# A change to a kernel

A Trainium2 kernel in raw Bass. Each change is traced through the code before it is run; then its result is given, and at the end why.

## The inputs

The reference program's inputs, by name, type and shape:

~~~text
x: float32 [6250, 256]
src: int32 [106250]
dst: int32 [106250]
edge_type_8: int32 [106250]
L0_gnn_w0: float32 [256, 256]
L0_gnn_w1: float32 [256, 256]
L1_gnn_W: float32 [8, 256, 256]
L1_gnn_attn_src: float32 [8, 32]
L1_gnn_attn_dst: float32 [8, 32]
~~~

## The kernel

This version passes the check below. Parts that the changes do not touch are left out, as marked.

~~~python
from contextlib import ExitStack
import concourse.bass as bass
from concourse import mybir
P = 128
F32 = mybir.dt.float32
BF16 = mybir.dt.bfloat16
I32 = mybir.dt.int32
ALU = mybir.AluOpType
ACT = mybir.ActivationFunctionType
X = mybir.AxisListType.X
BIG = 1.0e30
NO_NODE = 8191.0
# ... lines 13 to 15 left out
def graph_layers(nc, x, xT, src, dst, etype, w0, w1, W, WT, attn_src, attn_dst, out):
    N, D = x.shape
    E = src.shape[0]
    R = W.shape[0]
    H, HD = attn_src.shape
    DC = D // P
    NT = -(-N // P) + 1
    NT += NT % 2
    NP_ = NT * P
    ET = -(-E // P)
    TAIL = E - (ET - 1) * P
    B = P // H
    NB = -(-(ET + NT - 2) // B)
    STEPS = B * NB
    BLK = -(-STEPS // P)
    KP = BLK * P
    FULL = (ET - 1) // P
    REST = (ET - 1) - FULL * P
    RH = R * H
    AW = D + H
    KW = 2 * P + 2
    SLOTS = B + 1
    assert D == H * HD and B * H == P
    BK = NT // 2
    SPAN = 2 * P
    KR = BLK * P
    FULLR = E // KR
    PP = 4
    TB = PP * BLK
    NBT = -(-(-(-E // KR)) // PP)
    HC = P // 2
# ... lines 47 to 53 stand in the diff
    def dram(name, shape, dt):
# ... lines 55 to 61 stand in the diff
    feat_d = dram("feat_d", [3, KP * P], BF16)
    last_d = dram("last_d", [1 + KP], F32)
    first_d = dram("first_d", [KP + 1], F32)
    whole_d = dram("whole_d", [2, KP], F32)
    level_d = dram("level_d", [KP // B, 2 * H * SLOTS], F32)
    with ExitStack() as ctx:
        def sb(name, shape, dt):
            return ctx.enter_context(nc.sbuf_tensor(name, shape, dt))
        def sem(name):
            return ctx.enter_context(nc.semaphore(name))
        nodes = sb("nodes", [P, NT * AW], F32)
        RW = 25600
        region = sb("region", [P, RW], F32)
        ZW = 4864 + NT * RH
        edge_z = sb("edge_z", [P, ZW], F32)
        type_t = sb("type_t", [P, KP], F32)
        local_t = sb("local_t", [P, KP], F32)
        idx_t = sb("idx_t", [P, KP], I32)
        ident = sb("ident", [P, P], F32)
        iota_row = sb("iota_row", [P, P], F32)
        iota_n = sb("iota_n", [P, SPAN], F32)
        nfeat = sb("nfeat", [P, P], BF16)
        pick = sb("pick", [P, H * SLOTS], F32)
        ones = sb("ones", [P, 1], F32)
        part = sb("part", [P, 1], F32)
        minus_half = sb("minus_half", [P, 2], F32)
        iota8 = sb("iota8", [P, R], F32)
        tile_row = sb("tile_row", [1, KP], I32)
        bucket_row = sb("bucket_row", [1, KR], I32)
        wab = sb("wab", [P, DC, 2 * RH], F32)
        ps = ctx.enter_context(nc.psum_tensor("ps", [P, 8, 512], F32))
        def view(base, at, *shape):
            n = 1
            for s in shape:
                n *= s
            v = base[:, at:at + n]
            names = "abcd"[:len(shape)]
            if len(shape) > 1:
                v = v.rearrange(f"p ({' '.join(names)}) -> p {' '.join(names)}",
                                **{k: s for k, s in zip(names, shape)})
            return v
        GA = 13312
        src_i = view(region, 0, KR).bitcast(I32)
        dst_i = view(region, KR, KR).bitcast(I32)
        loc_i = view(region, 2 * KR, KR).bitcast(I32)
        bt = view(region, 3 * KR, KR)
        v_row = view(region, 4 * KR, KR)
        q_row = view(region, 5 * KR, KR)
        count = [view(region, (6 + n) * KR, KR) for n in range(2)]
        place = [view(region, (8 + n) * KR, KR) for n in range(3)]
# ... lines 112 to 115 left out
        cnt, cols_f, cols_to, col_at, col_128, new_f, wins_to, base, start = [view(region, o + BK * n, BK) for n in range(9)]; o += 9 * BK
        cols_i = view(region, o, BK).bitcast(I32); o += BK
        ends_i = view(region, o, 2, BK).bitcast(I32); o += 2 * BK
        ends_f = view(region, o, 2, BK); o += 2 * BK
        wd = view(region, o, 2, BK); o += 2 * BK
        col_of = view(region, o, BLK, BK); o += BLK * BK
        assert o <= GA and P // PP == 8 * PP
        it_i = view(region, 8 * KR, KR).bitcast(I32)
        S_c = [view(region, COLS * n, COLS) for n in range(2)]
        halves = [view(region, 2 * KR + 2 * HC * n, 2, HC) for n in range(2)]
        q_i = view(region, 9 * KR, KR).bitcast(I32)
        w_f = view(region, 10 * KR, KR)
        masks = [view(region, GA + KR // 2 * t, KR // 2).bitcast(BF16) for t in range(BK)]
        iota_c = view(region, RW - COLS, COLS)
# ... lines 130 to 155 stand in the diff
        step_f = view(region, o, BLK, 4 * P); o += BLK * 4 * P
        firsts = view(region, o, KP); o += KP
        cmp = view(region, o, KP); o += KP
        step_local = view(region, o, BLK, P); o += BLK * P
        assert o <= GA
        o = 0
        dm = view(region, o, BLK, P + 1); o += BLK * (P + 1)
        valid = view(region, o, BLK, P); o += BLK * P
        kl_rows = view(region, o, BLK, KW); o += BLK * KW
# ... lines 165 to 230 left out
        fore = view(edge_z, o, H, SLOTS); o += H * SLOTS
        back = view(edge_z, o, H * SLOTS + 1); o += H * SLOTS + 1
        picked = [view(edge_z, o + H * SLOTS * n, H * SLOTS) for n in range(2)]; o += 2 * H * SLOTS
        hm = view(edge_z, o, 1); o += 1
        inits = view(edge_z, o, 2); o += 2
        top = view(edge_z, o, H); o += H
        drop = view(edge_z, o, H); o += H
        factor = view(edge_z, o, H); o += H
        fm = view(edge_z, o, H); o += H
        x1_back = [view(edge_z, o + 2 * D * h, 2, D) for h in range(2)]; o += 4 * D
        assert o <= 4864
        o = 0
# ... lines 243 to 267 stand in the diff
        feat_in = [sem(f"feat_in{h}") for h in range(2)]
        kl_in = [sem(f"kl_in{h}") for h in range(2)]
        links_in = [sem(f"links_in{h}") for h in range(2)]
        x1_in = [sem(f"x1_in{h}") for h in range(2)]
        stored = [sem(f"stored{h}") for h in range(2)]
        h_stored = [sem(f"h_stored{h}") for h in range(2)]
        gath = [[sem(f"gath{s}{q}") for q in range(4)] for s in range(4)]
        block = ctx.enter_context(nc.Block())
        ds = bass.ds
        ITN = NT // 2
        assert NT % 2 == 0
        SU = {}
        PS = {"wab": 1, "counts": 2, "v": 3, "wide": 3, "q": 8, "bucket": 9}
        IN = {"wab": 1, "v": 3, "wide": 7, "q": 9, "w_f": 10, "bucket": 12, "cells": 12}
        def in_pairs(eng, first, end, body):
            with eng.Fori(0, (end - first) // 2) as i:
                for n in range(first, first + 2):
                    body(2 * i + n, n % 2, i + n // 2)
            if (end - first) % 2:
                body(end - 1, (end - 1) % 2, (end - 1) // 2)
        def read_tiles(eng, row, at, n):
            regs = [eng.alloc_register(f"tile{k}_{nc.next_id()}") for k in range(n)]
            eng.load(regs, row[0:1, ds(at, n)])
            return [eng.snap(r, min_val=0, max_val=NT - 1) for r in regs]
# ... lines 292 to 298 stand in the diff
            for i in range(-1, NB + 1):
                body(i, i % 4, i // 4)
        def on_scalar(k):
            return k % 4 == 0
        def window_ready(eng, k):
            if on_scalar(k):
                eng.wait_ge(win_a, k // 4 + 1)
            else:
                eng.wait_ge(win_v, k - k // 4)
# ... lines 308 to 310 left out
        def _(v):
            n = [0]
            def do(ins):
                n[0] += 1
                ins.then_inc(setup, 1)
                v.wait_ge(setup, n[0])
            v.memset(src_i, NT * P).then_inc(pads_set, 1)
            v.memset(dst_i, 0).then_inc(pads_set, 1)
            v.memset(minus_half[:, :], -0.5).then_inc(pads_set, 1)
            v.wait_ge(iotas, 2)
# ... lines 321 to 350 left out
            v.tensor_copy(bt, loc_i).then_inc(bt_made, 1)
            v.wait_ge(bt_made, 1)
            for t in range(MASKED):
                v.tensor_scalar(masks[t], bt, float(t), 0.0, ALU.is_equal, ALU.add,
                                accum_out=cnt[:, t:t + 1]).then_inc(masked, 1)
# ... lines 356 to 358 left out
            v.scalar_tensor_tensor(out=v_row, in0=v_row, scalar=1.0, in1=count[0], op0=ALU.add,
                                   op1=ALU.mult).then_inc(v_made, 1)
            v.wait_ge(v_made, 1)
            v.wait_ge(sort_ps, PS["counts"])
# ... lines 363 to 368 left out
            do(v.tensor_tensor(col_at, cols_to, cols_f, ALU.subtract))
            do(v.tensor_scalar(col_128, col_at, float(P), None, ALU.mult))
            do(v.tensor_tensor(ends_i[:, 0, :], first_p, col_128, ALU.add))
            do(v.scalar_tensor_tensor(out=ends_i[:, 1, :], in0=past_p, scalar=float(HC - 1), in1=col_128,
                                      op0=ALU.add, op1=ALU.add))
            do(v.tensor_scalar(ends_i, ends_i, 6, None, ALU.logical_shift_right))
            do(v.tensor_copy(ends_f, ends_i))
            do(v.tensor_tensor(new_f, ends_f[:, 1, :], ends_f[:, 0, :], ALU.subtract))
            do(v.tensor_tensor_scan(wins_to, each, new_f, 0.0, ALU.mult, ALU.add))
            do(v.tensor_tensor(wd[:, 0, :], wins_to, new_f, ALU.subtract))
            do(v.tensor_tensor(base, ends_f[:, 0, :], wd[:, 0, :], ALU.subtract))
# ... lines 380 to 386 stand in the diff
            def put(t):
                v.wait_ge(scans, t + 1)
                if t >= 3:
# ... lines 390 to 403 stand in the diff
            do(v.tensor_reduce(goes_f, jumps, X, ALU.add))
            do(v.tensor_scalar(goes_i, goes_f, part[:, 0:1], None, ALU.add))
            do(v.tensor_scalar(col_i, goes_i, 1, None, ALU.logical_shift_right))
            do(v.tensor_scalar(odd_i, goes_i, 1, None, ALU.bitwise_and))
            do(v.tensor_copy(goes_col, col_i))
            SU["goes"] = n[0]
            do(v.tensor_copy(sides[:, 1, :], odd_i))
            do(v.tensor_scalar(sides[:, 0, :], sides[:, 1, :], -1.0, 1.0, ALU.mult, ALU.add))
            v.wait_ge(sort_in, IN["q"])
            v.tensor_scalar(w_i, q_i, 6, None, ALU.logical_shift_right).then_inc(wp_made, 1)
            v.tensor_scalar(p_i, q_i, HC - 1, None, ALU.bitwise_and).then_inc(wp_made, 1)
            v.wait_ge(wp_made, 2)
            v.wait_ge(sort_in, IN["v"])
# ... lines 417 to 422 stand in the diff
            def windows_of(k):
                if k >= 4:
                    v.wait_ge(moved, k - 3)
                v.tensor_tensor(win[k % 4], iota_row[:, 0:WW].unsqueeze(1).to_broadcast([P, TB, WW]),
                                w_i[:, TB * k:TB * k + TB].unsqueeze(2).to_broadcast([P, TB, WW]),
                                ALU.is_equal).then_inc(win_v, 1)
            def halves_of(k):
                v.wait_ge(moved, k + 1)
                if k >= 2:
                    v.wait_ge(o_ps, k - 1)
                v.tensor_tensor(halves[k % 2][0:WW, :, :], ps[0:WW, 2 + k % 2, 0:HC].unsqueeze(1).to_broadcast([WW, 2, HC]),
                                sides[0:WW, :, k].unsqueeze(2).to_broadcast([WW, 2, HC]), ALU.mult).then_inc(halves_made, 1)
# ... lines 435 to 447 left out
            for h in range(2):
                v.wait_ge(sort_in, IN["cells"] + h + 1)
                v.tensor_scalar(y_idx[:, h * OH:(h + 1) * OH], cells_i[:, h * OH:(h + 1) * OH], 9, None,
                                ALU.logical_shift_right).then_inc(y_ready, 1)
# ... lines 452 to 547 left out
            def whole_steps():
                v.wait_ge(firsts_io, 16 * 3)
                do(v.tensor_tensor(kl_rows[:, :, P + 1], kl_rows[:, :, KW - 1], kl_rows[:, :, P], ALU.mult))
                SU["kl"] = n[0]
            def link_rows():
                NBX = KP // B
                v.wait_ge(links_io, 16 * 4)
                v.memset(links_x, 0.0).then_inc(links_made, 1)
                v.wait_ge(links_made, 1)
                v.tensor_copy(links_x[0:NBX, 0, :, 1:SLOTS],
                              links_c[0:NBX, 0, :].unsqueeze(1).to_broadcast([NBX, H, B])).then_inc(links_made, 1)
                v.tensor_copy(links_x[0:NBX, 1, :, 0:B],
# ... lines 560 to 566 stand in the diff
                    v.wait_ge(segs0, k + 1)
                    if k:
                        v.wait_ge(added0, k)
                    into = sums0[:, ds(bucket[u] * (2 * D), 2 * D)]
                    v.tensor_tensor(into, ps[:, u, :], into, ALU.add).then_inc(added0, 1)
            for g in range(NG):
                if g % 4 == 0:
                    some = min(16, COLS - 4 * g)
                    v.load(bucket_regs[0:some], bucket_row[0:1, 4 * g:4 * g + some])
                    bucket = [v.snap(r, min_val=0, max_val=BK - 1) for r in bucket_regs[0:some]]
# ... lines 577 to 667 left out
            def add_sums(b, q, tile):
                for u in range(4):
                    at = B * b + 4 * q + u
# ... lines 671 to 784 left out
            def residual_sums(it, par, turns):
# ... lines 786 to 803 left out
                for h in range(2):
                    v.wait_ge(stats_made, 2 * (ITN + it) + h + 1)
                    v.sem_inc(stats_seen, 1)
                    v.bn_aggr(moments[par][:, h, :], stats[h][:, :]).then_inc(aggr_made, 1)
                v.wait_ge(aggr_made, 2 * (ITN + it) + 2)
                v.tensor_scalar(veps[par][:, :], moments[par][:, :, 1], LN_EPS, None, ALU.add).then_inc(veps_made, 1)
# ... lines 810 to 813 left out
        def _(sp):
            sp.wait_ge(pads_set, 2)
            for a, arr in ((src_i, src), (dst_i, dst)):
                sp.dma_start(a[0:FULLR, :], arr[0:FULLR * KR].rearrange("(p e) -> p e", e=KR)).then_inc(edges_in, 16)
                sp.dma_start(a[FULLR:FULLR + 1, 0:E - FULLR * KR],
                             arr[FULLR * KR:E].rearrange("(p e) -> p e", p=1)).then_inc(edges_in, 16)
            for a, att in enumerate((attn_src, attn_dst)):
                sp.dma_start(acol[:, a, :], att.rearrange("h d -> (h d)").rearrange("(c p) -> p c", p=P),
                             allow_slow_non_contiguous=True).then_inc(acol_in, 16)
            sp.dma_start(w_nat, W.rearrange("r (c p) f -> p r c f", p=P)).then_inc(w_in, 16)
            for a, w in enumerate((w1, w0)):
                sp.dma_start(w01[:, :, a * D:(a + 1) * D], w.rearrange("(c p) n -> p c n", p=P)).then_inc(w_in, 16)
            def load_chunk(it):
                if it >= 2:
                    sp.wait_ge(y_ps, 2 * (it - 1))
                some = min(2 * P, N - 2 * it * P)
                sp.dma_start(x_t[it % 2][:, :, 0:some], xT[:, 2 * it * P:2 * it * P + some]
                             .rearrange("(c p) n -> p c n", p=P)).then_inc(xt_in[it % 2], 16)
            load_chunk(0)
            load_chunk(1)
# ... lines 834 to 842 stand in the diff
                             arr[0:FULL * P * P].rearrange("(b p e) -> p b e", p=P, e=P)).then_inc(edges_in, 16)
                sp.dma_start(rows_i[0:REST, a, FULL, :],
                             arr[FULL * P * P:(ET - 1) * P].rearrange("(p e) -> p e", e=P)).then_inc(edges_in, 16)
                sp.dma_start(rows_i[REST:REST + 1, a, FULL, 0:TAIL],
                             arr[(ET - 1) * P:E].rearrange("(p e) -> p e", p=1)).then_inc(edges_in, 16)
            sp.wait_ge(setup, SU["rows"])
            sp.dma_start(edge_rows_d.rearrange("(b p) n -> p b n", p=P), rows_f).then_inc(rows_stored, 16)
            sp.wait_ge(setup, SU["tiles"])
            sp.dma_start(step_tile_d.rearrange("(b p) -> p b", p=P), j_i[:, 0:BLK],
                         allow_slow_non_contiguous=True).then_inc(steps_stored, 16)
            sp.wait_ge(steps_stored, 16)
            sp.dma_start(tile_row[:, :], step_tile_d.rearrange("(a k) -> a k", a=1)).then_inc(steps_stored, 16)
            sp.wait_ge(setup, SU["lasts"])
            sp.dma_start(last_d[0:1].rearrange("(a n) -> a n", a=1), dm[0:1, 0, 0:1]).then_inc(lasts_io, 16)
            sp.dma_start(last_d[1:1 + KP].rearrange("(b p) -> p b", p=P), dm[:, :, P],
                         allow_slow_non_contiguous=True).then_inc(lasts_io, 16)
            sp.wait_ge(lasts_io, 32)
            sp.dma_start(dm[:, :, 0], last_d[0:KP].rearrange("(b p) -> p b", p=P),
                         allow_slow_non_contiguous=True).then_inc(lasts_io, 16)
            sp.wait_ge(setup, SU["feats"])
            for a in range(3):
                sp.dma_start(feat_d[a, :].rearrange("(b p e) -> p b e", p=P, e=P), feats[a]).then_inc(feat_kept, 16)
            sp.wait_ge(setup, SU["firsts_kept"])
            sp.dma_start(first_d[KP:KP + 1].rearrange("(a n) -> a n", a=1), dm[0:1, 0, 0:1]).then_inc(firsts_io, 16)
            sp.dma_start(first_d[0:KP].rearrange("(b p) -> p b", p=P), kl_rows[:, :, 0],
                         allow_slow_non_contiguous=True).then_inc(firsts_io, 16)
            sp.wait_ge(firsts_io, 32)
# ... lines 870 to 911 left out
            def load_steps(b, par):
                sp.wait_ge(st_ps, 4 * b + 4)
                sp.dma_start(feat[par][0:3, :], feat_d[:, ds(B * P * b, B * P)]).then_inc(feat_in[par], 16)
                sp.wait_ge(peaked, b + 1)
# ... lines 916 to 919 left out
            def load_x1(it, par):
                sp.wait_ge(sum_made, it + 1)
                sp.dma_start(x1_back[par], x1_d[ds(2 * it * P, 2 * P), :]
                             .rearrange("(t p) n -> p t n", p=P)).then_inc(x1_in[par], 16)
            def store_out(it):
                for h in range(2):
                    sp.wait_ge(fin_made, 2 * it + h + 5)
# ... lines 927 to 931 left out
                store_out(it - 2)
            in_pairs(sp, 2, ITN, last_pair)
            store_out(ITN - 2)
            sp.wait_ge(fin_made, NT - 2 + 5)
            sp.dma_start(out[(NT - 2) * P:N, :], fin[0][0:N - (NT - 2) * P, :]).then_inc(stored[0], 16)
            sp.wait_ge(stored[0], 16 * ((NT - 2) // 2 + 2))
            sp.wait_ge(stored[1], 16 * ((NT - 2) // 2 + 1))
        @block.gpsimd
        def _(g):
# ... lines 941 to 951 stand in the diff
                g.tensor_tensor(at[k % 3], at[k % 3], v_col[:, TB * k:TB * k + TB].unsqueeze(2).to_broadcast([P, TB, HC]),
                                ALU.mult).then_inc(at_filled, 1)
            node_bound = g.snap(g.to_reg(NP_ - 1))
            row_bound = g.snap(g.to_reg(NP_ * R - 1))
            def gather_columns(c):
                if c >= RING:
                    g.wait_ge(segs0, 4 * (c - RING) + 4)
                g.sem_inc(pool_turns, 1)
                for u in range(4):
# ... lines 961 to 967 stand in the diff
                for b in range(BLK):
                    g.indirect_dma_start(step_f[:, b, :], None, edge_rows_d,
                                         bass.IndirectOffsetOnAxis(ap=i_i[:, b:b + 1], axis=0),
                                         bounds_check=KP - 1, oob_is_err=True).then_inc(step_rows, 16)
            for h in range(2):
                g.wait_ge(y_stored[h], 16 * ((ITN + 1 - h) // 2))
            g.wait_ge(y_ready, 1)
            for c in range(NG):
                if 4 * c <= OH < 4 * c + 4:
                    g.wait_ge(y_ready, 2)
# ... lines 978 to 980 left out
            def inverse_deviation(it, par):
                g.wait_ge(veps_made, it + 1)
                g.tensor_tensor(rstd[par][:, :], veps[par][:, :], minus_half[:, :], ALU.pow).then_inc(rstd_made, 1)
            in_pairs(g, 0, ITN, lambda it, par, turns: inverse_deviation(it, par))
            for h in range(2):
                g.wait_ge(h_stored[h], 16 * (ITN + 1))
            ha_rows = ha_d.rearrange("n (r w) -> (n r) w", w=AW)
            def gather(b, s):
                for q in range(4):
                    g.wait_ge(segs, B * b + 4 * q + 4)
                    g.sem_inc(pool_turns, 1)
                    for u in range(4):
                        k = 4 * q + u
                        g.indirect_dma_start(rows[s][:, k, :], None, ha_rows,
                                             bass.IndirectOffsetOnAxis(ap=idx_t[:, B * b + k:B * b + k + 1], axis=0),
                                             bounds_check=row_bound, oob_is_err=True).then_inc(gath[s][q], 16)
# ... lines 997 to 999 left out
            def finish(it, par, turns):
                g.wait_ge(veps_made, ITN + it + 1)
                g.tensor_tensor(rstd[par][:, :], veps[par][:, :], minus_half[:, :], ALU.pow).then_inc(rstd_made, 1)
            in_pairs(g, 0, ITN, finish)
        @block.scalar
        def _(a):
            a.wait_ge(setup, SU["iotas"])
            a.wait_ge(bt_made, 1)
            for t in range(MASKED, BK):
                k = t - MASKED
                if k >= 2:
                    a.wait_ge(counted, k - 1)
                a.activation(place[1 + k % 2], bt, ACT.Abs, bias=iota_row[:, t:t + 1], scale=-1.0).then_inc(s_near, 1)
                a.wait_ge(s_near, k + 1)
                a.activation(masks[t], place[1 + k % 2], ACT.Relu, bias=ones[:, 0:1], scale=-1.0,
                             accum_out=cnt[:, t:t + 1]).then_inc(counted, 1)
            a.wait_ge(sort_ps, PS["wab"])
            wps = ps[:, 6, 0:DC * 2 * RH].rearrange("p (c r a h) -> p c r a h", c=DC, r=R, a=2)
            for c in range(DC):
                a.copy(wab[:, c, 0:RH].rearrange("p (r h) -> p r h", r=R), wps[:, c, :, 0, :])
                last = a.copy(wab[:, c, RH:2 * RH].rearrange("p (h r) -> p r h", r=R), wps[:, c, :, 1, :])
            last.then_inc(sort_in, 1)
            def by_blocks(row):
                return row.rearrange("p (t b) -> p b t", b=BLK)
            a.wait_ge(sort_ps, PS["v"])
            for n, blocks in enumerate((slice(0, 4), slice(4, BLK))):
                a.copy(by_blocks(v_col)[:, blocks, :],
                       ps[:, 2 + n, 0:(blocks.stop - blocks.start) * P].rearrange("p (b t) -> p b t", t=P)).then_inc(sort_in, 1)
            for n in range(4):
# ... lines 1029 to 1043 stand in the diff
                       ps[:, 6 + n, 0:(blocks.stop - blocks.start) * P].rearrange("p (b t) -> p b t", t=P)).then_inc(sort_in, 1)
            a.wait_ge(wp_made, 2)
            a.copy(w_f, w_i).then_inc(sort_in, 1)
            a.wait_ge(sort_in, IN["w_f"])
            def windows_of(k):
                if k >= 4:
                    a.wait_ge(moved, k - 3)
                to = win[k % 4]
                for j in range(TB):
                    last = a.activation(to[:, j, :], iota_row[:, 0:WW], ACT.Abs, bias=w_f[:, TB * k + j:TB * k + j + 1],
                                        scale=-1.0)
                last.then_inc(s_near, 1)
                a.wait_ge(s_near, BK - MASKED + k // 4 + 1 + max(k - 2, 0))
                a.activation(to, to, ACT.Relu, bias=ones[:, 0:1], scale=-1.0).then_inc(win_a, 1)
            def columns_of(k):
                if k >= 2:
                    a.wait_ge(o_ps, k - 1)
                a.activation(S_c[k % 2], iota_c, ACT.Abs, bias=goes_col[:, k:k + 1], scale=-1.0).then_inc(s_near, 1)
                a.wait_ge(s_near, BK - MASKED + k + 1 + (k + 6) // 4)
                a.activation(S_c[k % 2], S_c[k % 2], ACT.Relu, bias=ones[:, 0:1], scale=-1.0).then_inc(s_made, 1)
            a.wait_ge(setup, SU["goes"])
            windows_of(0)
            for k in range(NBT):
# ... lines 1067 to 1069 left out
                if k == 2:
                    a.wait_ge(sort_ps, PS["bucket"])
# ... lines 1072 to 1187 left out
        def _(t):
            t.wait_ge(setup, SU["blk"])
            t.wait_ge(w_in, 48)
            for fc in range(DC):
                for r in range(R):
                    for c in range(DC):
                        mm = t.matmul(ps[:, 6, fc * 2 * RH + r * 2 * H:fc * 2 * RH + (r + 1) * 2 * H],
                                      lhsT=w_nat[:, r, c, fc * P:(fc + 1) * P], rhs=blk[:, c, :],
                                      start=(c == 0), stop=(c == DC - 1))
            mm.then_inc(sort_ps, 1)
            t.wait_ge(masked, MASKED)
            t.wait_ge(counted, BK - MASKED)
            for n, lhsT in enumerate((earlier, batch_first, batch_past, ones[:, 0:1].to_broadcast([P, P]))):
                mm = t.matmul(ps[:, 7, BK * n:BK * n + BK], lhsT=lhsT, rhs=cnt, start=True, stop=True)
            mm.then_inc(sort_ps, 1)
            def turn_rows(row, bank):
                for b in range(BLK):
                    mm = t.transpose(ps[:, bank + b // 4, (b % 4) * P:(b % 4) * P + P], row[:, b * P:b * P + P], ident[:, :])
                return mm
            t.wait_ge(v_made, 1)
            turn_rows(v_row, 2).then_inc(sort_ps, 1)
            t.wait_ge(setup, SU["wd"])
            t.wait_ge(sort_in, IN["wab"])
            for n in range(4):
                for k in range(8 * n, 8 * n + 8):
                    mm = t.matmul(ps[:, 4 + n, 2 * BK * (k - 8 * n):2 * BK * (k - 8 * n) + 2 * BK],
# ... lines 1214 to 1229 stand in the diff
            def move(k):
                t.wait_ge(at_filled, k + 1)
                window_ready(t, k)
                if k >= 2:
                    t.wait_ge(halves_made, k - 1)
                else:
                    t.wait_ge(sort_in, IN["v"])
                for j in range(TB):
                    mm = t.matmul(ps[0:WW, 2 + k % 2, 0:HC], lhsT=win[k % 4][:, j, :], rhs=at[k % 3][:, j, :],
                                  start=(j == 0), stop=(j == TB - 1))
                mm.then_inc(moved, 1)
            def settle(k):
                t.wait_ge(halves_made, k + 1)
                t.wait_ge(s_made, k + 1)
                for h in range(2):
                    mm = t.matmul(ps[:, 4 + h, 0:OH], lhsT=halves[k % 2][0:WW, :, :].rearrange("p s n -> p (s n)"),
                                  rhs=S_c[k % 2][0:WW, h * OH:(h + 1) * OH], start=(k == 0), stop=(k == NBT - 1))
                mm.then_inc(o_ps, 1)
            for k in range(NBT):
# ... lines 1249 to 1255 stand in the diff
                    mm.then_inc(sort_ps, 1)
                if k:
                    settle(k - 1)
# ... lines 1259 to 1272 stand in the diff
                for b in range(BLK):
                    mm = t.matmul(ps[:, 4 + b // 4, (b % 4) * P:(b % 4) * P + P], lhsT=cf[:, b:b + 1].to_broadcast([P, P]),
                                  rhs=ident[:, :], start=True, stop=True)
                mm.then_inc(firsts_made, 1)
            def turn_tables(b):
                t.wait_ge(setup, SU["local"])
                if b >= 2:
                    t.wait_ge(tables_out, b - 1)
                    t.wait_ge(local_out, b - 1)
                for n in range(2):
                    t.transpose(ps[:, 4 + b % 2, n * P:n * P + P], step_f[:, b, (n + 2) * P:(n + 3) * P], ident[:, :])
                t.transpose(ps[:, 6 + b % 2, 0:P], step_local[:, b, :], ident[:, :]).then_inc(tables_ps, 1)
# ... lines 1285 to 1290 left out
            t.sem_inc(xt_ps, 2)
            t.wait_ge(wT_in, 16)
            t.wait_ge(tables_out, BLK)
            t.wait_ge(local_out, BLK)
            t.wait_ge(steps_stored, 32)
            t.wait_ge(added0, COLS)
            def turn_nodes(it, par):
                t.wait_ge(xn_made, 2 * it + 6)
                t.wait_ge(xts_made, it + 1)
                for h in range(2):
                    for c in range(DC):
                        mm = t.transpose(ps[:, 2, (h * DC + c) * P:(h * DC + c + 1) * P],
                                         xn[par][:, h, c * P:(c + 1) * P], ident[:, :])
                mm.then_inc(xt_ps, 1)
            def tables(it, par):
                t.wait_ge(xts_made, it + 2)
                for h in range(2):
                    tile = 2 * it + h
                    for q in range(4):
                        t.wait_ge(h_copied, 4 * tile + q + 1)
                        for c in range(DC):
                            mm = t.matmul(ps[:, 4 + q, :], lhsT=xts[par][:, h, c, :],
# ... lines 1313 to 1315 left out
                    for c in range(DC):
                        mm = t.matmul(ps[:, 3, 0:2 * RH], lhsT=xts[par][:, h, c, :], rhs=wab[:, c, :],
# ... lines 1318 to 1341 left out
            def destination_scores(b, q, tile):
# ... lines 1343 to 1347 left out
                for u in range(4):
                    mm = t.matmul(ps[:, 5 + q % 2, RH * u:RH * u + RH], lhsT=st[q % 2][:, u, :],
# ... lines 1350 to 1358 left out
            def batch(i, s, t4):
# ... lines 1360 to 1381 left out
                if c:
                    t.wait_ge(run_made, i + 1)
                    t.wait_ge(hm_made, i + 1)
                    for n, col in enumerate((run[:, P - 1:P], hm)):
                        mm = t.matmul(ps[:, 7, n * P:n * P + P], lhsT=col.to_broadcast([P, P]), rhs=ident[:, :],
# ... lines 1387 to 1420 left out
~~~

## The check

Each version is built for the chip and then run in the instruction-level simulator with its race detector on. The run must end, and the outputs must be finite and agree with the reference within bounds. A version can fail by a data race, a semaphore race, a deadlock, NaN or inf, wrong values, a read of memory that it has not written, or a refusal by the build. The simulator fills memory that was never written with NaN and refuses most reads of bytes that still belong to an earlier tile. The race detector takes semaphore waits and drains, with what follows from them, as order. Queue order serves between TensorE's matmuls and transposes, except in the row-tile case below; on another engine it does not order a compute instruction's write after an earlier compute instruction's read, whatever the distance. It also counts as data races, when nothing orders them, two engines on one PSUM bank and 32-partition quadrant, reads included; two matmuls from different row tiles of one tiling mode into one bank and quadrant; and two Pool instructions in which different Q7 cores both read or both write the same 16 partitions, the cores being counted from each operand's start partition. A wait on an engine's compute instruction covers its earlier compute instructions. Most reads of SBUF or PSUM bytes last written under another tensor's name are refused, padding included.

## Change 1, to the kernel above

~~~diff
--- before.py
+++ after.py
@@ -47,7 +47,8 @@
     WW = (TB * P + BK * (2 * HC - 2)) // HC
     COLS = -(-((E + BK * (P - 1)) // P) // 8) * 8
     NG = COLS // 4
-    RING = 8
+    RING = 6
+    PARTS = 3
     OH = COLS // 2
     MASKED = 13
     assert WW <= P and COLS <= KR and OH <= 512 and E <= P * KR and NP_ * 512 < 2 ** 24
@@ -55,7 +56,7 @@
         return nc.dram_tensor(name, shape, dt, kind="Internal").ap()
     edge_rows_d = dram("edge_rows_d", [KP, 4 * P], F32)
     step_tile_d = dram("step_tile_d", [KP], I32)
-    y_d = dram("y_d", [NP_, D], F32)
+    y_d = dram("y_d", [NP_, PARTS * D], BF16)
     ha_d = dram("ha_d", [NP_, R * AW], F32)
     x1_d = dram("x1_d", [NP_, D], F32)
     kl_d = dram("kl_d", [KP * H, KW], F32)
@@ -130,26 +131,29 @@
         cells_i = iota_c.bitcast(I32)
         assert BK * KR // 2 <= RW - GA - COLS and 2 * COLS <= 2 * KR
         win = [view(region, GA + TB * WW * n, TB, WW) for n in range(3)] + [view(region, 3 * KR, TB, WW)]
-        at = [view(region, GA + 3 * TB * WW, TB, HC), view(region, 3 * KR + TB * WW, TB, HC),
-              view(edge_z, 2 * COLS, TB, HC)]
+        at = [view(region, GA + 3 * TB * WW, TB, HC), view(region, 3 * KR + TB * WW, TB, HC)]
         assert GA + 3 * TB * WW + TB * HC <= RW - COLS and 3 * KR + TB * (WW + HC) <= 9 * KR
-        assert TB * HC <= 2 * DC * D + 4 * DC * P
         o = 0
         y_idx = view(edge_z, o, COLS).bitcast(I32); o += COLS
         y_local = view(edge_z, o, COLS); o += COLS
         w01 = view(edge_z, o, DC, 2 * D); o += 2 * DC * D
         x_t = [view(edge_z, o + 2 * DC * P * n, DC, 2 * P) for n in range(2)]; o += 4 * DC * P
-        y_two = [view(edge_z, o + 2 * D * n, 2, D) for n in range(2)]; o += 4 * D
+        y_two = [view(edge_z, o + PARTS * D * n, PARTS * D).bitcast(BF16)
+                 .rearrange("p (t a n) -> p t a n", t=2, a=PARTS) for n in range(2)]; o += 2 * PARTS * D
         misc = view(edge_z, o, 512); o += 512
-        w_i = view(edge_z, o, KR).bitcast(I32); o += KR
-        p_i = view(edge_z, o, KR).bitcast(I32); o += KR
-        v_col = view(edge_z, o, KR); o += KR
-        assert o <= ZW
+        at.append(view(edge_z, o, TB, HC))
+        y_rest = [view(edge_z, o + 2 * D * n, 2, D) for n in range(2)]; o += TB * HC
+        assert 4 * D <= TB * HC
+        assert o <= ZW and KR <= KP
+        w_i, p_i, v_col = idx_t[:, 0:KR], local_t[:, 0:KR].bitcast(I32), type_t[:, 0:KR]
         w_nat = view(nodes, NT * D - R * DC * D, R, DC, D)
         sums0 = view(nodes, 0, NT * D)
-        rows0 = [view(region, GA + 4 * D * n, 4, D) for n in range(RING)]
-        sel0 = [view(region, GA + 4 * D * RING + 4 * SPAN * n, 4, SPAN) for n in range(4)]
-        assert GA + 4 * D * RING + 16 * SPAN <= RW
+        rows0 = [view(region, GA + 2 * PARTS * D * n, 2 * PARTS * D).bitcast(BF16)
+                 .rearrange("p (u n) -> p u n", u=4) for n in range(RING)]
+        o = GA + 2 * PARTS * D * RING
+        sel0 = [view(region, o + 2 * SPAN * n, 2 * SPAN).bitcast(BF16)
+                .rearrange("p (u n) -> p u n", u=4) for n in range(4)]
+        assert o + 8 * SPAN <= RW
         o = 0
         rows_i = view(region, o, 3, BLK, P).bitcast(I32); o += 3 * BLK * P
         rows_f = view(region, o, BLK, 4 * P); o += BLK * 4 * P
@@ -243,25 +247,25 @@
         den = view(region, o, 2, 2, H); o += 4 * H
         res = [view(region, o + 2 * D * h, 2, D) for h in range(2)]; o += 4 * D
         fin = [view(region, o + D * h, D) for h in range(2)]; o += 2 * D
-        names = """pads_set edges_in acol_in w_in iotas setup sort_ps sort_in y_ps y_done y_kept bt_made masked counted v_made
-            wd_made cells_made scans places summed wp_made at_made at_filled win_v win_a moved halves_made s_near s_made
-            o_ps y_ready segs0 sel0_near sel0_made added0 pool_turns rows_stored firsts_made step_rows steps_stored
-            tables_ps tables_out local_out lasts_io feat_kept firsts_io kl_kept links_io links_made wT_in relu_made
-            stats_made stats_seen aggr_made veps_made rstd_made xn_made xt_ps xts_made ab_ps ab_copied h_made h_copied
-            begun mask_made st_ps st_made b_made prod_made bsel_made z_made zl_made turned sloped run_made
-            hm_made lev_ps lev_in swept picked_made fore_made drop_made carry_kept peaked shifted factors fm_made fm_ps
-            scaled exps w_turned w_ready aparts sel_made acc_zero msgs segs added den_made rden_made res_made sum_made
-            fin_made""".split()
-        (pads_set, edges_in, acol_in, w_in, iotas, setup, sort_ps, sort_in, y_ps, y_done, y_kept, bt_made, masked,
-         counted, v_made, wd_made, cells_made, scans, places, summed, wp_made, at_made, at_filled, win_v, win_a, moved,
-         halves_made, s_near, s_made, o_ps, y_ready, segs0, sel0_near, sel0_made, added0, pool_turns, rows_stored,
-         firsts_made, step_rows, steps_stored, tables_ps, tables_out, local_out, lasts_io, feat_kept, firsts_io,
-         kl_kept, links_io, links_made, wT_in, relu_made, stats_made, stats_seen, aggr_made, veps_made, rstd_made,
-         xn_made, xt_ps, xts_made, ab_ps, ab_copied, h_made, h_copied, begun, mask_made, st_ps, st_made,
-         b_made, prod_made, bsel_made, z_made, zl_made, turned, sloped, run_made, hm_made, lev_ps, lev_in, swept,
-         picked_made, fore_made, drop_made, carry_kept, peaked, shifted, factors, fm_made, fm_ps, scaled, exps,
-         w_turned, w_ready, aparts, sel_made, acc_zero, msgs, segs, added, den_made, rden_made, res_made, sum_made,
-         fin_made) = [sem(n) for n in names]
+        names = """pads_set edges_in acol_in w_in iotas setup sort_ps sort_in y_ps y_high y_left y_mid y_done bt_made
+            masked counted v_made wd_made cells_made scans places summed wp_made at_made at_filled win_v win_a moved
+            halves_made s_near s_made o_ps y_ready segs0 sel0_near sel0_made added0 pool_turns rows_stored firsts_made
+            step_rows steps_stored tables_ps tables_out local_out lasts_io feat_kept firsts_io kl_kept links_io links_made
+            wT_in relu_made stats_made stats_seen aggr_made veps_made rstd_made xn_made xt_ps xts_made ab_ps ab_copied
+            h_made h_copied begun mask_made st_ps st_made b_made prod_made bsel_made z_made zl_made turned sloped
+            run_made hm_made lev_ps lev_in swept picked_made fore_made drop_made carry_kept peaked shifted factors fm_made
+            fm_ps scaled exps w_turned w_ready aparts sel_made acc_zero msgs segs added den_made rden_made res_made
+            sum_made fin_made""".split()
+        (pads_set, edges_in, acol_in, w_in, iotas, setup, sort_ps, sort_in, y_ps, y_high, y_left, y_mid, y_done,
+         bt_made, masked, counted, v_made, wd_made, cells_made, scans, places, summed, wp_made, at_made, at_filled,
+         win_v, win_a, moved, halves_made, s_near, s_made, o_ps, y_ready, segs0, sel0_near, sel0_made, added0,
+         pool_turns, rows_stored, firsts_made, step_rows, steps_stored, tables_ps, tables_out, local_out, lasts_io,
+         feat_kept, firsts_io, kl_kept, links_io, links_made, wT_in, relu_made, stats_made, stats_seen, aggr_made,
+         veps_made, rstd_made, xn_made, xt_ps, xts_made, ab_ps, ab_copied, h_made, h_copied, begun,
+         mask_made, st_ps, st_made, b_made, prod_made, bsel_made, z_made, zl_made, turned, sloped, run_made, hm_made,
+         lev_ps, lev_in, swept, picked_made, fore_made, drop_made, carry_kept, peaked, shifted, factors, fm_made, fm_ps,
+         scaled, exps, w_turned, w_ready, aparts, sel_made, acc_zero, msgs, segs, added, den_made, rden_made, res_made,
+         sum_made, fin_made) = [sem(n) for n in names]
         xt_in = [sem(f"xt_in{h}") for h in range(2)]
         y_stored = [sem(f"y_stored{h}") for h in range(2)]
         x1_kept = [sem(f"x1_kept{h}") for h in range(2)]
@@ -292,7 +296,7 @@
         def ring(s, turn, by):
             return (s + by) % 4, turn + (s + by) // 4
         def turns0(s, q):
-            return (NG - 1 - (4 * q + s)) // RING + 1 if q < 2 else 0
+            return (NG - 1 - (4 * q + s)) // RING + 1 if 4 * q + s < RING else 0
         def is_batch(b):
             return not isinstance(b, int) or 0 <= b < NB
         def in_batches(eng, body):
@@ -380,7 +384,7 @@
             do(v.tensor_copy(wd[:, 1, :], base))
             do(v.tensor_tensor(wd[:, 1, 1:BK], base[:, 1:BK], base[:, 0:BK - 1], ALU.subtract))
             do(v.scalar_tensor_tensor(out=start, in0=base, scalar=float(-HC), in1=before_p, op0=ALU.mult, op1=ALU.add))
-            do(v.scalar_tensor_tensor(out=start, in0=start, scalar=-1.0, in1=col_128, op0=ALU.add, op1=ALU.add))
+            do(v.tensor_tensor(start, start, col_128, ALU.add))
             SU["wd"] = n[0]
             v.wait_ge(masked, MASKED)
             v.wait_ge(counted, BK - MASKED)
@@ -390,14 +394,26 @@
                     v.wait_ge(summed, t - 2)
                 v.scalar_tensor_tensor(out=place[t % 3], in0=bt, scalar=float(t), in1=count[t % 2],
                                        op0=ALU.is_equal, op1=ALU.mult).then_inc(places, 1)
+            def less_high(it):
+                if it >= 2:
+                    v.wait_ge(y_done, it - 1)
+                for h in range(2):
+                    tile = 2 * it + h
+                    v.wait_ge(y_high, tile + 1)
+                    v.tensor_tensor(y_rest[it % 2][:, h, :], ps[:, tile % 3, 0:D], y_two[it % 2][:, h, 0, :],
+                                    ALU.subtract).then_inc(y_left, 1)
             for t in range(BK):
                 if t >= 2:
                     v.wait_ge(places, t - 1)
-                v.tensor_tensor_scan(count[t % 2], ones[:, 0:1].to_broadcast([P, KR]), masks[t], start[:, t:t + 1],
-                                     ALU.mult, ALU.add).then_inc(scans, 1)
+                v.tensor_tensor_scan(count[t % 2], masks[t], masks[t], start[:, t:t + 1],
+                                     ALU.add, ALU.max).then_inc(scans, 1)
                 if t >= 1:
                     put(t - 1)
+                if t >= 2:
+                    less_high(t - 2)
             put(BK - 1)
+            for it in range(BK - 2, ITN):
+                less_high(it)
             v.wait_ge(sort_in, IN["wide"])
             do(v.scalar_tensor_tensor(out=jumps, in0=wide[:, :, 0:BK], scalar=part[:, 0:1], in1=wide[:, :, BK:2 * BK],
                                       op0=ALU.is_le, op1=ALU.mult))
@@ -417,6 +433,8 @@
             def places_of(k):
                 if k >= 3:
                     v.wait_ge(moved, k - 2)
+                elif k == 2:
+                    v.wait_ge(y_done, ITN)
                 tiles = slice(TB * k, TB * k + TB)
                 v.tensor_tensor(at[k % 3], iota_row[:, 0:HC].unsqueeze(1).to_broadcast([P, TB, HC]),
                                 p_i[:, tiles].unsqueeze(2).to_broadcast([P, TB, HC]), ALU.is_equal).then_inc(at_made, 1)
@@ -560,7 +578,6 @@
                               links_c[0:NBX, 1, :].unsqueeze(1).to_broadcast([NBX, H, B])).then_inc(links_made, 1)
             bucket_regs = [v.alloc_register(f"bucket{k}") for k in range(16)]
             v.wait_ge(sort_in, IN["bucket"])
-            v.wait_ge(y_done, NT)
             def add_columns(g, bucket):
                 for u in range(4):
                     k = 4 * g + u
@@ -834,9 +851,9 @@
             for it in range(ITN):
                 if it + 2 < ITN:
                     load_chunk(it + 2)
-                sp.wait_ge(y_kept, 2 * it + 2)
+                sp.wait_ge(y_done, it + 1)
                 sp.dma_start(y_d[2 * it * P:2 * it * P + 2 * P, :].rearrange("(t p) n -> p t n", p=P),
-                             y_two[it % 2]).then_inc(y_stored[it % 2], 16)
+                             y_two[it % 2].rearrange("p t a n -> p t (a n)")).then_inc(y_stored[it % 2], 16)
             sp.wait_ge(pads_set, 6)
             for a, arr in enumerate((dst, src, etype)):
                 sp.dma_start(rows_i[:, a, 0:FULL, :],
@@ -941,11 +958,19 @@
             g.iota(it_i, [[1, KR]], base=0, channel_multiplier=0).then_inc(iotas, 1)
             g.iota(pt_i, [[0, 1]], base=0, channel_multiplier=1).then_inc(iotas, 1)
             g.wait_ge(places, 1)
-            g.tensor_copy(q_row, place[0]).then_inc(summed, 1)
+            g.tensor_scalar(q_row, place[0], -1.0, None, ALU.add).then_inc(summed, 1)
+            def less_mid(it):
+                g.wait_ge(y_mid, 2 * it + 2)
+                g.tensor_tensor(y_two[it % 2][:, :, 2, :], y_rest[it % 2], y_two[it % 2][:, :, 1, :],
+                                ALU.subtract).then_inc(y_done, 1)
             for t in range(1, BK):
                 g.wait_ge(places, t + 1)
                 g.wait_ge(summed, t)
                 g.tensor_tensor(q_row, q_row, place[t % 3], ALU.add).then_inc(summed, 1)
+                if t >= 4:
+                    less_mid(t - 4)
+            for it in range(BK - 4, ITN):
+                less_mid(it)
             g.wait_ge(sort_in, IN["v"])
             for k in range(NBT):
                 g.wait_ge(at_made, k + 1)
@@ -961,7 +986,7 @@
                     k = 4 * c + u
                     g.indirect_dma_start(rows0[c % RING][:, u, :], None, y_d,
                                          bass.IndirectOffsetOnAxis(ap=y_idx[:, k:k + 1], axis=0),
-                                         bounds_check=node_bound, oob_is_err=True).then_inc(gath[c % 4][c % RING // 4], 16)
+                                         bounds_check=node_bound, oob_is_err=True).then_inc(gath[c % RING % 4][c % RING // 4], 16)
             def gather_step_rows():
                 g.wait_ge(setup, SU["tiles"])
                 g.wait_ge(rows_stored, 16)
@@ -1029,15 +1054,21 @@
                 a.wait_ge(sort_ps, PS["wide"] + n + 1)
                 a.copy(wide[:, 8 * n:8 * n + 8, :],
                        ps[:, 4 + n, 0:16 * BK].rearrange("p (k n) -> p k n", k=8)).then_inc(sort_in, 1)
-            def keep_products(tile):
+            def keep_high(tile):
                 par, h = tile // 2 % 2, tile % 2
                 a.wait_ge(y_ps, tile + 1)
                 if tile >= 4 and h == 0:
                     a.wait_ge(y_stored[par], 16 * ((tile // 2 - 2) // 2 + 1))
-                a.copy(y_two[par][:, h, :], ps[:, tile % 2, 0:D]).then_inc(y_kept, 1)
-                a.copy(sums0[:, tile * D:(tile + 1) * D], ps[:, tile % 2, D:2 * D]).then_inc(y_done, 1)
-            for tile in range(NT):
-                keep_products(tile)
+                a.copy(y_two[par][:, h, 0, :], ps[:, tile % 3, 0:D])
+                a.copy(sums0[:, tile * D:(tile + 1) * D], ps[:, tile % 3, D:2 * D]).then_inc(y_high, 1)
+            def keep_mid(tile):
+                a.wait_ge(y_left, tile + 1)
+                a.copy(y_two[tile // 2 % 2][:, tile % 2, 1, :], y_rest[tile // 2 % 2][:, tile % 2, :]).then_inc(y_mid, 1)
+            for tile in range(NT + 2):
+                if tile < NT:
+                    keep_high(tile)
+                if tile >= 2:
+                    keep_mid(tile - 2)
             a.wait_ge(sort_ps, PS["q"])
             for n, blocks in enumerate((slice(0, 4), slice(4, BLK))):
                 a.copy(by_blocks(q_i)[:, blocks, :],
@@ -1214,16 +1245,20 @@
                                   lhsT=ident[:, PP * k:PP * k + 1].to_broadcast([P, P]),
                                   rhs=wd.rearrange("p a n -> p (a n)"), start=True, stop=True)
                 mm.then_inc(sort_ps, 1)
-            for tile in range(NT):
+            def products(tile):
                 it, h = tile // 2, tile % 2
                 if h == 0:
                     t.wait_ge(xt_in[it % 2], 16 * (it // 2 + 1))
-                if tile >= 2:
-                    t.wait_ge(y_done, tile - 1)
+                if tile >= 3:
+                    t.wait_ge(y_left, tile - 2)
+                elif tile == 2:
+                    t.wait_ge(sort_in, IN["v"])
                 for c in range(DC):
-                    mm = t.matmul(ps[:, tile % 2, :], lhsT=x_t[it % 2][:, c, h * P:(h + 1) * P], rhs=w01[:, c, :],
+                    mm = t.matmul(ps[:, tile % 3, :], lhsT=x_t[it % 2][:, c, h * P:(h + 1) * P], rhs=w01[:, c, :],
                                   start=(c == 0), stop=(c == DC - 1))
                 mm.then_inc(y_ps, 1)
+            for tile in range(NT):
+                products(tile)
             t.wait_ge(summed, BK)
             t.wait_ge(sort_in, IN["wide"])
             turn_rows(q_row, 6).then_inc(sort_ps, 1)
@@ -1249,7 +1284,7 @@
                 move(k)
                 if k == 1:
                     t.wait_ge(setup, SU["bucket"])
-                    t.wait_ge(y_done, NT)
+                    t.wait_ge(y_left, NT)
                     for b in range(BLK):
                         mm = t.matmul(ps[0:1, b // 4, (b % 4) * P:(b % 4) * P + P], lhsT=b_f[:, b:b + 1], rhs=ident[:, :],
                                       start=True, stop=True)
@@ -1259,14 +1294,16 @@
             settle(NBT - 1)
             t.wait_ge(sort_in, IN["bucket"])
             def sum_columns(c):
-                t.wait_ge(gath[c % 4][c % RING // 4], 64 * (c // RING + 1))
+                t.wait_ge(gath[c % RING % 4][c % RING // 4], 64 * (c // RING + 1))
                 t.wait_ge(sel0_made, c + 1)
                 for u in range(4):
                     if c:
                         t.wait_ge(added0, 4 * (c - 1) + u + 1)
                     for h in range(2):
-                        mm = t.matmul(ps[:, u, h * D:(h + 1) * D], lhsT=sel0[c % 4][:, u, h * P:(h + 1) * P],
-                                      rhs=rows0[c % RING][:, u, :], start=True, stop=True)
+                        for a in range(PARTS):
+                            mm = t.matmul(ps[:, u, h * D:(h + 1) * D], lhsT=sel0[c % 4][:, u, h * P:(h + 1) * P],
+                                          rhs=rows0[c % RING][:, u, a * D:(a + 1) * D], start=(a == 0),
+                                          stop=(a == PARTS - 1))
                     mm.then_inc(segs0, 1)
             def first_edges():
                 t.wait_ge(setup, SU["firsts"])
~~~

### Trace

1. The diff in order.
- RING 8→6, PARTS=3. y_d becomes bf16 [NP_, 3D].
- at[2] moves in edge_z and shares its bytes with the new y_rest.
- y_two becomes bf16 with three parts.
- w_i, p_i and v_col move to idx_t, local_t and type_t. rows0 and sel0 become bf16.
- Semaphores: y_kept is removed; y_high, y_left and y_mid are new; y_done changes owner. turns0 is rewritten.
- `start` loses its -1. The scan changes to add/max. DVE gains less_high inside the scan loop. places_of(2) waits y_done.
- The DVE wait on y_done NT before add_columns goes. SP's store waits y_done.
- Pool subtracts 1 in q_row and gains less_mid. The gath indices change.
- ACT gets keep_high and keep_mid. PE products rotate over banks 0, 1, 2. The bucket wait becomes y_left. sum_columns accumulates three bf16 parts.

2. Space. A PSUM bank takes w01's 2D columns, so D=256 and DC=2. `slice(4, BLK)` gives BLK≥5, so KR≥640. Old edge_z use was 2·COLS+2048+1024+512+3KR. The new use is 2·COLS+2048+1536+512+TB·64, with TB·64=256·BLK=2KR. The difference is 512−KR, which is negative, so it fits ZW. 4D=1024 ≤ 2KR. In region, rows0 takes 6·1536=9216 and sel0 takes 4·512=2048. That is 11264 against 12288, so it is inside.

3. Ring semaphores. Slots 0..5 map to gath (0,0),(1,0),(2,0),(3,0),(0,1),(1,1) in both gather and sum. turns0 counts the trips of slot 4q+s below 6, which matches.

4. Do bf16 operands break the PE or DVE rules? sel0 and rows0 are both bf16. less_high has one PSUM input and one bf16 SBUF input. Pool's less_mid touches only SBUF. Each h group in a bank is complete before the other group's start, so clearing the bank's bits (the Trainium skill's PSUM page) harms no open sum. These are legal.

5. Banks. Product tile 2 writes bank 2, where v_row's transpose was read by ACT. It waits sort_in ≥3, which those copies supply. Tile 3 waits y_left ≥1, and y_left follows y_high, so both readers of bank 0 are finished. Tile 5 waits y_left ≥3, the reads of bank 2. move(0) rewrites bank 2 after at_filled, which follows at_made on DVE, issued after every less_high. This closes through the wait.

6. Moved names. v_col is written by ACT's copy and w_i, p_i by DVE before their printed readers. The tables that later fill type_t and its neighbours come from turn_tables, after the last settle and hence after every move. The lines that copy them out are left out.

7. Does the new three-engine chain make progress? NT/2=BK=ITN, and BK exceeds MASKED=13. The DVE loop is: `if t >= 2: v.wait_ge(places, t - 1)`, scan, `put(t - 1)`, then `less_high(t - 2)`. Each put increments places once, so put(0) gives places=1, which matches Pool's first `g.wait_ge(places, 1)`.
- DVE t=1: put(0), places 1.
- t=2: put(1), places 2; less_high(0) needs y_high 1 and 2.
- t=3: put(2), places 3; less_high(1) needs y_high 3 and 4.
- t=4: put(3) waits summed ≥1, places 4; less_high(2) begins with `if it >= 2: v.wait_ge(y_done, it - 1)`, that is y_done ≥1.

8. Can ACT and PE supply those y_high values? keep_high(0..3) need y_ps 1..4. Product 3 needs y_left 1, given by less_high(0), whose first wait is y_high 1. keep_mid(0) and keep_mid(1) come at ACT trips 2 and 3. They need y_left 1 and 2, both from less_high(0). So y_mid reaches 2, and this part flows.

9. Who raises y_done to 1? The diff removes ACT's increment. The only printed one is less_mid on Pool: `g.wait_ge(y_mid, 2 * it + 2)`, then the subtract with `then_inc(y_done, 1)`. Pool's loop is `for t in range(1, BK)`, with `g.wait_ge(places, t + 1)`, the add, then `if t >= 4: less_mid(t - 4)`.
- Pool t=1 waits places ≥2, t=2 waits ≥3, t=3 waits ≥4. All are met, and summed becomes 4.
- Pool t=4 waits places ≥5 before less_mid(0).

places=5 comes from put(4), which DVE issues at its t=5 trip. That is after less_high(2) in the t=4 trip, and less_high(2) is held on y_done ≥1. Pool is held on places ≥5.

10. Is there an off-by-one in that count? The initial Pool copy consumes put(0), and Pool t adds place[t % 3], produced by put(t). So Pool t=4 really needs put(4). DVE at t=4 has issued only put(0) to put(3). put is called only at t−1 and once after the loop. The cycle stands: DVE waits for less_mid(0), Pool waits for put(4), and put(4) sits behind the DVE wait. No timing alters it.

11. Does it repeat or stop others? ACT's keep_high(4) waits y_stored[0] ≥16. SP issues that store after y_done ≥1, so ACT and SP also stop. PE stops soon after for lack of y_left. No engine outside the loop can break it.

12. Other places, briefly. The scan now computes max(mask+state, mask). With `start` raised by 1 and q_row lowered by 1 it gives the old place while the running value stays nonnegative; whether `start` can be negative depends on omitted lines. The removed y_done wait before add_columns is covered by DVE's waits on y_high. places_of(2) waits y_done ITN, enough for y_rest if it were reached. sel0 values up to 255 are exact in bf16.

13. Weighing. The races examined are closed by waits, and nothing printed points to a refusal of an operand or of space. The DVE/Pool cycle at trip 4 holds on every schedule and is met early, before any output. The expected result is that the run never ends.

Verdict before the run: it deadlocks (chance of passing: 3 in 100).

### Result

The version deadlocked.

~~~text
DeadlockException: Deadlock detected!
simulate(): machine quiescent with 11 timeline(s) still parked — deadlock:
  Core 0: PL waits for DVE, DVE waits for PL.
  The program has branches, so an instruction said to be still to come may never run.
  Core 0: PL is stuck at I-24441 (EventSemaphore, just before kernel.py:969): places (Sem120) is 4 and must be >= 5. DVE I-213 (TensorScalarPtr, kernel.py:395) would add 1, but comes 5 instructions after I-205, where DVE is stuck; 20 more instructions would add to it.
  Core 0: DVE is stuck at I-205 (EventSemaphore, just before kernel.py:403): y_done (Sem112) is 0 and must be >= 1. PL I-24444 (TensorTensor, kernel.py:964) would add 1, but comes 2 instructions after I-24441, where PL is stuck; 24 more instructions would add to it.
  Core 0: PE is stuck at I-32738 (EventSemaphore, just before kernel.py:1257): xt_in1 (Sem206) is 16 and must be >= 32. SP I-24017 (DMACopy, kernel.py:847) would add 16, but comes 1 instruction after I-24015, where SP is stuck; 2
~~~

## Trying a fix

Steps 9 and 10 found this fault. Pool's `places` 4 against 5 is the trip `t = 4` wait ahead of `less_mid(0)`. DVE's `y_done` 0 against 1 is the wait in `less_high(2)`, ahead of `put(4)`. PE's `xt_in1` wait follows SP, and the cut tail adds nothing needed.

~~~diff
--- before.py
+++ after.py
@@ -968,7 +968,7 @@
                 g.wait_ge(summed, t)
                 g.tensor_tensor(q_row, q_row, place[t % 3], ALU.add).then_inc(summed, 1)
-                if t >= 4:
-                    less_mid(t - 4)
-            for it in range(BK - 4, ITN):
+                if t >= 3:
+                    less_mid(t - 3)
+            for it in range(BK - 3, ITN):
                 less_mid(it)
             g.wait_ge(sort_in, IN["v"])
~~~

Pool trip 3 now needs only `places` 4 before `less_mid(0)`, and `put(3)` precedes `less_high(2)`. In general `less_mid(t - 3)` needs `less_high(t - 3)`, issued before `put(t)`. The tail covers the last three pairs, so `y_done` still ends at `ITN`. SP and ACT then advance. The remaining risk is a hidden race in the moved views, or wrong places where `start` is negative, both resting partly on left-out lines. Chance of passing: 80 in 100.

The patched version passed the check.

The run confirms that the one-trip shift cures the cycle; it was not run on a chip. No wait, buffer or part of the change is given up, and no other printed lag needs mending. "needs only `places` 4" is false: trip 3 also has `g.wait_ge(summed, t)`, and `less_mid(0)` needs `y_mid` ≥ 2, both supplied. The pass speaks for the moved views and `start` on the check's inputs only.

## Why change 1 failed

Each engine's stream stops at an unmet wait, so a wait is safe only if its supplier needs nothing that the waiting engine issues later. This comes from the code and the message. Before the change, DVE and Pool exchanged only `places` and `summed` in these loops, and ACT raised `y_done`. A chip would hang too; the Trainium skill's hang-debugging page lists unsatisfiable semaphore waits as a cause.

The trace in hindsight. The forecast before the run was right. Steps 7 and 9 decided it, and step 10 confirmed that no count was off by one.

Step 11 is false in "PE stops soon after for lack of y_left". less_high(0) and less_high(1) bring `y_left` to 4, which is all that tile 6 asks. PE stops at tile 6 on `xt_in1` ≥ 32, because SP's `load_chunk(3)` comes after its `y_done` ≥ 1 wait.

Steps 6 and 12 left open the later tables and the sign of `start`, and step 12 took the values of `sel0` as given; all rest on left-out lines. The patched version's pass settles these for the check, not for a chip.

To carry over. When work of another pipeline is interleaved into existing loops on two engines, write for each added wait the trip that supplies it, and check that this trip needs nothing the waiting engine issues later; different lags, here t - 2 and t - 4, can close a cycle.
